# Layer-norm statistics for two graphs from one interleaved bn_stats, without bn_aggr

A Trainium2 kernel in raw Bass, reviewed for correctness before it was run.

## The reference

~~~python
import numpy as np
import jax
import jax.numpy as jnp
def _softmax(x, axis=-1):
    return jax.nn.softmax(x, axis=axis)
def _gelu(x):
    return jax.nn.gelu(x, approximate=True)
def _silu(x):
    return jax.nn.silu(x)
def _sigmoid(x):
    return jax.nn.sigmoid(x)
def _layernorm(x, axis=-1, eps=1e-05):
    m = jnp.mean(x, axis=axis, keepdims=True)
    v = jnp.var(x, axis=axis, keepdims=True)
    return (x - m) / jnp.sqrt(v + eps)
def _scatter_add(tgt, idx, src, axis=0):
    return tgt.at[idx].add(src)
def _segment_sum(src, seg, n):
    return jax.ops.segment_sum(src, seg, n)
kernel_name = 'mk_adj_resnorm_d2_adj_r2_c1d30c'
def setup_inputs(seed: int=0):
    np.random.seed(seed)
    _w = jnp.asarray
    def _rec_inputs():
        import jax
        import jax.numpy as jnp
        _gk = jax.random.key(seed)
        x = 7.22e-05 + 1 * jax.random.normal(jax.random.fold_in(_gk, 1), (64, 128, 256), jnp.float32)
        _w = (1.0 + jnp.arange(128, dtype=jnp.float32)) ** (-0.5)
        _w = _w / _w.mean()
        _pij = jnp.clip(0.03125 * _w[:, None] * _w[None, :], 0.0, 1.0)
        _a = jax.random.uniform(jax.random.fold_in(_gk, 2), (64, 128, 128)) < _pij
        _a = jnp.logical_or(_a, jnp.eye(128, dtype=bool))
        _af = _a.astype(jnp.float32)
        _af = _af * jax.random.uniform(jax.random.fold_in(_gk, 3), (64, 128, 128), jnp.float32, 0.05, 1)
        adj = _af
        _nm = jnp.ones((64, 128), dtype=bool)
        nodemask = jnp.where(_nm, 1.0, 0.0).astype(jnp.float32)
        return (x, adj, nodemask)
    x, adj, nodemask = _rec_inputs()
    def _L0_gnn_setup():
        import jax, jax.numpy as jnp
        import numpy as np
        B, N, IN_DIM, ATT_DIM = (2, 4096, 256, 256)
        key = jax.random.key(seed)
        k1, k2, k3, k4 = jax.random.split(key, 4)
        X = jax.random.normal(k1, (B, N, IN_DIM), dtype=jnp.float32)
        adj = jax.random.uniform(k2, (B, N, N), dtype=jnp.float32)
        mask = jnp.ones((B, N), dtype=jnp.float32)
        Wqk = jax.random.normal(k3, (IN_DIM, 2 * ATT_DIM), dtype=jnp.float32) / np.sqrt(IN_DIM)
        Wv = jax.random.normal(k4, (IN_DIM, IN_DIM), dtype=jnp.float32) / np.sqrt(IN_DIM)
        return {'X': X, 'adj': adj, 'mask': mask, 'Wqk': Wqk, 'Wv': Wv}
    _L0_gnn_all = _L0_gnn_setup()
    _L0_gnn_in = {k: v for k, v in _L0_gnn_all.items() if k in ('Wqk', 'Wv')}
    del _L0_gnn_all
    def _L1_gnn_setup():
        import jax, jax.numpy as jnp
        import numpy as np
        B, N, D = (8, 1024, 256)
        key = jax.random.key(seed)
        ks = jax.random.split(key, 8)
        scale = 0.5 / np.sqrt(D)
        x = jax.random.normal(ks[0], (B, N, D), dtype=jnp.float32)
        adj = jax.random.uniform(ks[1], (B, N, N), dtype=jnp.float32)
        Wq_w = jax.random.normal(ks[2], (D, D), dtype=jnp.float32) * scale
        Wk_w = jax.random.normal(ks[3], (D, D), dtype=jnp.float32) * scale
        Wv_w = jax.random.normal(ks[4], (D, D), dtype=jnp.float32) * scale
        Wq_b = jnp.zeros((D,), dtype=jnp.float32)
        Wk_b = jnp.zeros((D,), dtype=jnp.float32)
        Wv_b = jnp.zeros((D,), dtype=jnp.float32)
        return {'x': x, 'adj': adj, 'Wq_w': Wq_w, 'Wq_b': Wq_b, 'Wk_w': Wk_w, 'Wk_b': Wk_b, 'Wv_w': Wv_w, 'Wv_b': Wv_b}
    _L1_gnn_all = _L1_gnn_setup()
    _L1_gnn_in = {k: v for k, v in _L1_gnn_all.items() if k in ('Wq_w', 'Wq_b', 'Wk_w', 'Wk_b', 'Wv_w', 'Wv_b')}
    del _L1_gnn_all
    return {'x': x, 'adj': adj, 'nodemask': nodemask, 'L0_gnn_Wqk': _L0_gnn_in['Wqk'], 'L0_gnn_Wv': _L0_gnn_in['Wv'], 'L1_gnn_Wq_w': _L1_gnn_in['Wq_w'], 'L1_gnn_Wq_b': _L1_gnn_in['Wq_b'], 'L1_gnn_Wk_w': _L1_gnn_in['Wk_w'], 'L1_gnn_Wk_b': _L1_gnn_in['Wk_b'], 'L1_gnn_Wv_w': _L1_gnn_in['Wv_w'], 'L1_gnn_Wv_b': _L1_gnn_in['Wv_b']}
def reference(x, adj, nodemask, L0_gnn_Wqk, L0_gnn_Wv, L1_gnn_Wq_w, L1_gnn_Wq_b, L1_gnn_Wk_w, L1_gnn_Wk_b, L1_gnn_Wv_w, L1_gnn_Wv_b):
    import jax
    import jax.numpy as jnp
    def _L0_gnn_ref(X, adj, mask, Wqk, Wv):
        import jax, jax.numpy as jnp
        import numpy as np
        B, N, IN_DIM, ATT_DIM = (2, 4096, 256, 256)
        qk = X @ Wqk
        q, k = jnp.split(qk, 2, axis=-1)
        v = X @ Wv
        att_dim = q.shape[-1]
        inv_scale = 1.0 / jnp.sqrt(jnp.float32(att_dim))
        k_m = k * mask[:, :, None]
        agg = jnp.einsum('bij,bjd->bid', adj, k_m)
        w = inv_scale * mask * jnp.einsum('bid,bid->bi', q, agg)
        L = jax.nn.softmax(w, axis=1)[:, :, None] * v
        return L
    def _L1_gnn_ref(x, adj, Wq_w, Wq_b, Wk_w, Wk_b, Wv_w, Wv_b):
        import jax, jax.numpy as jnp
        import numpy as np
        B, N, D = (8, 1024, 256)
        query = jnp.einsum('bnd,od->bno', x, Wq_w) + Wq_b
        keyt = jnp.einsum('bnd,od->bno', x, Wk_w) + Wk_b
        value = jnp.einsum('bnd,od->bno', x, Wv_w) + Wv_b
        weight = jnp.einsum('bqd,bkd->bqk', query, keyt)
        weight = adj * jnp.exp(weight)
        weight = weight / jnp.sum(weight, axis=2, keepdims=True)
        return jnp.einsum('bqk,bkd->bqd', weight, value)
    x = _layernorm(x + _L0_gnn_ref(x, adj, nodemask, L0_gnn_Wqk, L0_gnn_Wv), axis=-1)
    x = _layernorm(x + _L1_gnn_ref(x, adj, L1_gnn_Wq_w, L1_gnn_Wq_b, L1_gnn_Wk_w, L1_gnn_Wk_b, L1_gnn_Wv_w, L1_gnn_Wv_b), axis=-1)
    return x
_drawn_inputs = setup_inputs
def setup_inputs(seed=0):
    import zlib
    import numpy as np
    out = dict(_drawn_inputs(seed))
    spreads = {'L1_gnn_Wq_b': (0.0, 0.1), 'L1_gnn_Wk_b': (0.0, 0.1), 'L1_gnn_Wv_b': (0.0, 0.1)}
    factors = {}
    for name, (base, spread) in spreads.items():
        noise = np.random.default_rng([zlib.crc32(name.encode()), seed]).standard_normal(out[name].shape)
        drawn = base * np.exp(spread * noise) if base else spread * noise
        out[name] = jnp.asarray(drawn.astype(out[name].dtype))
    for name, factor in factors.items():
        out[name] = (out[name] * factor).astype(out[name].dtype)
    return out
~~~

## The kernel before

This version passed the check below.

~~~python
from contextlib import ExitStack
import concourse.bass as bass
from concourse import mybir
F32 = mybir.dt.float32
F32R = mybir.dt.float32r
ALU = mybir.AluOpType
ACT = mybir.ActivationFunctionType
AX = mybir.AxisListType
GRAPHS, NODES, DIM = 64, 128, 256
HALVES = DIM // 128
PAIRS = GRAPHS // 2
PAIR_X = 2 * DIM
PAIR_N = 2 * NODES
ADJ_COLS = PAIR_N + 2
VAL_COLS = DIM + 2
EPS = 1e-5
ATT_SCALE = 1.0 / 16.0
P0_COLS = 4 * DIM + HALVES * DIM
P1_COLS = HALVES * (3 * DIM + 2)
WARM_UP = 5
LOOP_FROM, LOOP_TO, UNROLL = 4, 28, 4
FIRST, LAST = -2, PAIRS + 2
def exists(pair):
    return not isinstance(pair, int) or 0 <= pair < PAIRS
def build(nc, x_pairs, xt_pairs, adjt_pairs, params0, params1, value_bias, out_pairs):
    ctx = ExitStack()
    with ctx:
        def sb(name, shape, dt=F32):
            return ctx.enter_context(nc.sbuf_tensor(name, shape, dt))
        def sem(name):
            return ctx.enter_context(nc.semaphore(name))
        def sems(name, n):
            return [sem(f"{name}{i}") for i in range(n)]
        p0 = sb("p0", [128, P0_COLS])
        p1 = sb("p1", [128, P1_COLS])
        wqkT = p0[:, 0:4 * DIM].rearrange("p (t a) -> p t a", t=4)
        wv0 = p0[:, 4 * DIM:P0_COLS].rearrange("p (t a) -> p t a", t=HALVES)
        wq1, wk1 = (p1[:, n * HALVES * (DIM + 1):(n + 1) * HALVES * (DIM + 1)].rearrange("p (t a) -> p t a", t=HALVES)
                    for n in range(2))
        wv1T = p1[:, 2 * HALVES * (DIM + 1):P1_COLS].rearrange("p (t a) -> p t a", t=HALVES)
        bq, bk = wq1[:, :, DIM], wk1[:, :, DIM]
        bq_wide = sb("bq_wide", [128, HALVES, 128])
        bv_all = sb("bv_all", [128, DIM])
        ident = sb("ident", [128, 128])
        minus_half = sb("minus_half", [128, 4])
        w0_hi = sb("w0_hi", [128, HALVES, 2 * DIM], F32R)
        w0_lo = sb("w0_lo", [128, HALVES, 2 * DIM], F32R)
        at_hi = sb("at_hi", [128, HALVES, DIM], F32R)
        at_lo = sb("at_lo", [128, HALVES, DIM], F32R)
        wv1_hi = sb("wv1_hi", [128, HALVES, VAL_COLS], F32R)
        wv1_lo = sb("wv1_lo", [128, HALVES, VAL_COLS], F32R)
        z_bias = sb("z_bias", [128, HALVES])
        s_bias = sb("s_bias", [128, 1])
        x_raw = [sb(f"x_raw{i}", [128, PAIR_X]) for i in range(4)]
        adjt = [sb(f"adjt{i}", [128, ADJ_COLS]) for i in range(4)]
        xt_raw = [sb(f"xt_raw{i}", [128, PAIR_X]) for i in range(2)]
        xt_hi = [sb(f"xt_hi{i}", [128, HALVES, 2, 128], F32R) for i in range(2)]
        xt_lo = [sb(f"xt_lo{i}", [128, HALVES, 2, 128], F32R) for i in range(2)]
        x_hi = [sb(f"x_hi{i}", [128, PAIR_X], F32R) for i in range(2)]
        x_lo = [sb(f"x_lo{i}", [128, PAIR_X], F32R) for i in range(2)]
        adjm = sb("adjm", [128, PAIR_N])
        adjm_hi = [sb(f"adjm_hi{i}", [128, PAIR_N], F32R) for i in range(2)]
        adjm_lo = [sb(f"adjm_lo{i}", [128, PAIR_N], F32R) for i in range(2)]
        agg = sb("agg", [128, 2, DIM])
        w_col = sb("w_col", [128, 2])
        neg_max = sb("neg_max", [2, 1])
        exp_sum = sb("exp_sum", [2, 1])
        exp_row = sb("exp_row", [2, 128])
        inv_sum = sb("inv_sum", [2, 1])
        inv_diag = sb("inv_diag", [2, 2])
        p_col = sb("p_col", [128, 2])
        x1_sum = [sb(f"x1_sum{i}", [128, PAIR_X]) for i in range(2)]
        x1 = [sb(f"x1_{i}", [128, PAIR_X]) for i in range(2)]
        x1b = [sb(f"x1b{i}", [128, PAIR_X]) for i in range(2)]
        x1t = sb("x1t", [128, HALVES, 2, 128])
        x1t_hi = sb("x1t_hi", [128, HALVES, 2, 128], F32R)
        x1t_lo = sb("x1t_lo", [128, HALVES, 2, 128], F32R)
        z = sb("z", [128, HALVES, PAIR_N])
        val = sb("val", [128, 2, VAL_COLS])
        score_bias = sb("score_bias", [128, 2])
        exp_s = sb("exp_s", [128, PAIR_N])
        edge = sb("edge", [128, PAIR_N])
        den_inv = sb("den_inv", [128, 2])
        x2 = [sb(f"x2_{i}", [128, PAIR_X]) for i in range(4)]
        stats1 = sb("stats1", [128, 2, 6])
        stats2 = sb("stats2", [128, 2, 6])
        mean_var = sb("mean_var", [128, 4, 2])
        var_eps = sb("var_eps", [128, 4])
        rstd = sb("rstd", [128, 4])
        shift = sb("shift", [128, 4])
        ps = ctx.enter_context(nc.psum_tensor("ps", [128, 8, 512], F32))
        x1t_ps = ps[:, 0, :].rearrange("p (t g n) -> p t g n", t=HALVES, g=2)
        z_ps = ps[:, 0, :].rearrange("p (t n) -> p t n", t=HALVES)
        sum_ps = ps[:, 1:3, :]
        score_ps = ps[:, 1:3, 384:512]
        val_ps = ps[:, 3:5, :]
        y_ps = ps[:, 5:7, 0:DIM]
        agg_ps = ps[:, 5:7, DIM:2 * DIM]
        w_row_ps = ps[0:2, 5, 0:NODES]
        p_col_ps = ps[:, 6, 0:2]
        v0_ps = ps[:, 7, :].rearrange("p (g d) -> p g d", g=2)
        m0_ps = ps[:, 1:3, 0:DIM]
        at_ps = ps[:, 3:5, 0:DIM + 1]
        bias_ps = ps[:, 1, 256:256 + HALVES + 1]
        wqk_loaded, wv0_loaded, params1_loaded, bv_loaded = sem("wqk_loaded"), sem("wv0_loaded"), sem("params1_loaded"), sem("bv_loaded")
        x_loaded, adj_loaded, xt_loaded = sems("x_loaded", 4), sems("adj_loaded", 4), sems("xt_loaded", 2)
        out_stored = sems("out_stored", 4)
        ident_zeroed, ident_ready, consts_ready = sem("ident_zeroed"), sem("ident_ready"), sem("consts_ready")
        bq_widened = sem("bq_widened")
        m0_done, at_done, bias_done = sem("m0_done"), sem("at_done"), sem("bias_done")
        m0_hi_done, m0_lo_done, wv0_hi_done, wv0_lo_done = sem("m0_hi_done"), sem("m0_lo_done"), sem("wv0_hi_done"), sem("wv0_lo_done")
        wv1_hi_done, wv1_lo_done, at_hi_done, at_lo_done = sem("wv1_hi_done"), sem("wv1_lo_done"), sem("at_hi_done"), sem("at_lo_done")
        biases_ready = sem("biases_ready")
        y_done = sems("y_done", 2)
        x1t_done, w_row_done, p_col_done, v0_done = sem("x1t_done"), sem("w_row_done"), sem("p_col_done"), sem("v0_done")
        sum_done, z_done, val_done, score_done = sem("sum_done"), sem("z_done"), sem("val_done"), sem("score_done")
        xt_hi_done, x_hi_done, adjm_hi_done = sem("xt_hi_done"), sem("x_hi_done"), sem("adjm_hi_done")
        agg_copied = sems("agg_copied", 2)
        x1t_copied, row_exp_done, z_copied = sem("x1t_copied"), sem("row_exp_done"), sem("z_copied")
        val_copied, score_exp_done, x1_done, out_done = sem("val_copied"), sem("score_exp_done"), sem("x1_done"), sem("out_done")
        w_done = sems("w_done", 2)
        row_max_done, inv_sum_done, inv_diag_done, p_copied = sem("row_max_done"), sem("inv_sum_done"), sem("inv_diag_done"), sem("p_copied")
        x1_sum_done, stats1_done, x1t_hi_done, x1t_lo_done = sem("x1_sum_done"), sem("stats1_done"), sem("x1t_hi_done"), sem("x1t_lo_done")
        score_bias_done, edge_done, den_inv_done = sem("score_bias_done"), sem("edge_done"), sem("den_inv_done")
        x2_done, stats2_done = sem("x2_done"), sem("stats2_done")
        norms_ready = sem("norms_ready")
        mean_var_done, var_eps_done, shift_done = sem("mean_var_done"), sem("var_eps_done"), sem("shift_done")
        first_xt_lo_done, first_x_lo_done = sem("first_xt_lo_done"), sem("first_x_lo_done")
        xt_lo_done, adjm_done, adjm_lo_done = sem("xt_lo_done"), sem("adjm_done"), sem("adjm_lo_done")
        x1b_done, rstd_done = sem("x1b_done"), sem("rstd_done")
        def graph(g, width=DIM):
            return slice(g * width, (g + 1) * width)
        def transfers4(u, r):
            return 4 * (u - r % 4) + 16
        def transfers2(u, r):
            return 8 * (u - r % 2) + 16
        def norms(t):
            return t + 2
        def slots(eng, slot):
            for t in range(FIRST, LOOP_FROM):
                slot(t, t)
            with eng.Fori(LOOP_FROM, LOOP_TO - UNROLL + 1, UNROLL) as base:
                for j in range(UNROLL):
                    slot(base + j, LOOP_FROM + j)
            for t in range(LOOP_TO, LAST + 1):
                slot(t, t)
        block = ctx.enter_context(nc.Block())
        @block.sync
        def _(sp):
            def load_x(u, r):
                sp.dma_start(x_raw[r % 4][:, :], x_pairs[u]).then_inc(x_loaded[r % 4], 16)
            def load_xt(u, r):
                sp.dma_start(xt_raw[r % 2][:, :], xt_pairs[u]).then_inc(xt_loaded[r % 2], 16)
            def load_adj(u, r):
                sp.dma_start(adjt[r % 4][:, :], adjt_pairs[u]).then_inc(adj_loaded[r % 4], 16)
            def slot(t, r):
                if exists(t + 3) and exists(t - 1):
                    sp.wait_ge(edge_done, t)
                    load_adj(t + 3, r + 3)
                if exists(t + 4) and exists(t + 2):
                    if r + 2 == 0:
                        sp.wait_ge(first_xt_lo_done, 1)
                    else:
                        sp.wait_ge(xt_lo_done, t + 2)
                    load_xt(t + 4, r + 4)
                if exists(t + 4) and exists(t):
                    sp.wait_ge(x1_sum_done, t + 1)
                    load_x(t + 4, r + 4)
                if exists(t - 3):
                    sp.wait_ge(out_done, t - 2)
                    sp.dma_start(out_pairs[t - 3], x2[(r - 3) % 4][:, :]).then_inc(out_stored[(r - 3) % 4], 16)
            sp.dma_start(p0[:, 0:4 * DIM], params0[:, 0:4 * DIM]).then_inc(wqk_loaded, 16)
            for u in range(2):
                load_adj(u, u)
                load_xt(u, u)
                load_x(u, u)
                if u == 0:
                    sp.dma_start(p0[:, 4 * DIM:P0_COLS], params0[:, 4 * DIM:P0_COLS]).then_inc(wv0_loaded, 16)
                    sp.dma_start(p1[:, :], params1).then_inc(params1_loaded, 16)
                    sp.dma_start(bv_all[:, :], value_bias.partition_broadcast(128)).then_inc(bv_loaded, 16)
            for u in range(2, 4):
                load_adj(u, u)
                load_x(u, u)
            for q in out_stored:
                sp.sem_inc(q, 16)
            slots(sp, slot)
            for q in out_stored:
                sp.wait_ge(q, 16 + 16 * PAIRS // 4)
        @block.gpsimd
        def _(pool):
            def mask_adj(u, r):
                pool.wait_ge(adj_loaded[r % 4], transfers4(u, r))
                if exists(u - 1):
                    pool.wait_ge(adjm_lo_done, u)
                a = adjt[r % 4]
                nc.gpsimd.tensor_tensor(
                    adjm[:, :].rearrange("p (g n) -> p g n", g=2),
                    a[:, 0:PAIR_N].rearrange("p (g n) -> p g n", g=2),
                    a[:, PAIR_N:ADJ_COLS].unsqueeze(2).broadcast_to([128, 2, NODES]), ALU.mult)\
                    .then_inc(adjm_done, 1)
            def split_adjm(u, r):
                pool.wait_ge(adjm_hi_done, u + 1)
                nc.gpsimd.tensor_tensor(adjm_lo[r % 2][:, :], adjm[:, :],
                                        adjm_hi[r % 2][:, :].bitcast(F32), ALU.subtract).then_inc(adjm_lo_done, 1)
            def slot(t, r):
                if exists(t + 3):
                    pool.wait_ge(xt_hi_done, t + 4)
                    nc.gpsimd.tensor_tensor(
                        xt_lo[(r + 3) % 2][:, :, :, :].rearrange("p t g n -> p (t g n)"), xt_raw[(r + 3) % 2][:, :],
                        xt_hi[(r + 3) % 2][:, :, :, :].rearrange("p t g n -> p (t g n)").bitcast(F32), ALU.subtract)\
                        .then_inc(xt_lo_done, 1)
                if exists(t + 3):
                    mask_adj(t + 3, r + 3)
                if exists(t + 1) or exists(t - 2):
                    pool.wait_ge(var_eps_done, norms(t))
                    if exists(t):
                        pool.wait_ge(x1_done, t + 1)
                    if exists(t - 3):
                        pool.wait_ge(out_done, t - 2)
                    nc.gpsimd.tensor_tensor(rstd[:, :], var_eps[:, :], minus_half[:, :], ALU.pow).then_inc(rstd_done, 1)
                if exists(t + 3) and r + 3 >= 2:
                    pool.wait_ge(x_hi_done, t + 4)
                    nc.gpsimd.tensor_tensor(x_lo[(r + 3) % 2][:, :], x_raw[(r + 3) % 4][:, :],
                                            x_hi[(r + 3) % 2][:, :].bitcast(F32), ALU.subtract)
                if exists(t + 3):
                    split_adjm(t + 3, r + 3)
                if r == -2:
                    pool.wait_ge(wv1_hi_done, 1)
                    nc.gpsimd.tensor_tensor(wv1_lo[:, :, 0:DIM], wv1T, wv1_hi[:, :, 0:DIM].bitcast(F32), ALU.subtract)\
                        .then_inc(wv1_lo_done, 1)
                if exists(t):
                    pool.wait_ge(x1_done, t + 1)
                    if isinstance(t, int) and t == 0:
                        pool.wait_ge(bv_loaded, 16)
                    nc.gpsimd.tensor_tensor(
                        x1b[r % 2][:, :].rearrange("p (g d) -> p g d", g=2),
                        x1[r % 2][:, :].rearrange("p (g d) -> p g d", g=2),
                        bv_all[:, :].unsqueeze(1).broadcast_to([128, 2, DIM]), ALU.add).then_inc(x1b_done, 1)
            nc.gpsimd.memset(ident[:, :], 0.0).then_inc(ident_zeroed, 1)
            nc.gpsimd.memset(minus_half[:, :], -0.5)
            nc.gpsimd.memset(wv1_hi[:, :, DIM:VAL_COLS].bitcast(F32), 0.0)
            nc.gpsimd.memset(wv1_lo[:, :, DIM:VAL_COLS].bitcast(F32), 0.0)
            nc.gpsimd.memset(val[:, :, DIM:DIM + 1], 1.0)
            nc.gpsimd.memset(val[:, :, DIM + 1:VAL_COLS], 0.0).then_inc(consts_ready, 1)
            pool.wait_ge(ident_zeroed, 1)
            nc.gpsimd.affine_select(out=ident[:, :], in_=ident[:, :], compare_op=ALU.not_equal, fill=1.0, base=0,
                                    pattern=[[-1, 128]], channel_multiplier=1).then_inc(ident_ready, 1)
            pool.wait_ge(consts_ready, 1)
            mask_adj(0, 0)
            split_adjm(0, 0)
            slots(pool, slot)
        @block.scalar
        def _(act):
            def copy_agg(u, g):
                act.wait_ge(y_done[g], u + 1)
                if exists(u - 1):
                    act.wait_ge(w_done[g], u)
                nc.scalar.copy(agg[:, g, :], agg_ps[:, g, :]).then_inc(agg_copied[g], 1)
            def split_xt(u, r):
                act.wait_ge(xt_loaded[r % 2], transfers2(u, r))
                if exists(u - 2):
                    act.wait_ge(v0_done, u - 1)
                nc.scalar.copy(xt_hi[r % 2][:, :, :, :].rearrange("p t g n -> p (t g n)"),
                               xt_raw[r % 2][:, :]).then_inc(xt_hi_done, 1)
            def split_x(u, r):
                act.wait_ge(x_loaded[r % 4], transfers4(u, r))
                nc.scalar.copy(x_hi[r % 2][:, :], x_raw[r % 4][:, :]).then_inc(x_hi_done, 1)
            def split_adjm(u, r):
                act.wait_ge(adjm_done, u + 1)
                nc.scalar.copy(adjm_hi[r % 2][:, :], adjm[:, :]).then_inc(adjm_hi_done, 1)
            def norm(out, in_, first, done):
                for g in range(2):
                    n = first + g
                    last = nc.scalar.activation(out[:, graph(g)], in_[:, graph(g)], ACT.Identity,
                                                bias=shift[:, n:n + 1], scale=rstd[:, n:n + 1])
                last.then_inc(done, 1)
            def slot(t, r):
                if exists(t - 1):
                    act.wait_ge(score_done, t)
                    act.wait_ge(score_bias_done, t)
                    if exists(t - 2):
                        act.wait_ge(edge_done, t - 1)
                    for g in range(2):
                        last = nc.scalar.activation(exp_s[:, graph(g, NODES)], score_ps[:, g, :], ACT.Exp,
                                                    bias=score_bias[:, g:g + 1])
                    last.then_inc(score_exp_done, 1)
                if exists(t):
                    act.wait_ge(x1t_done, t + 1)
                    nc.scalar.copy(x1t[:, :, :, :], x1t_ps).then_inc(x1t_copied, 1)
                if exists(t + 3):
                    split_xt(t + 3, r + 3)
                if exists(t + 2):
                    copy_agg(t + 2, 0)
                if exists(t + 3):
                    split_x(t + 3, r + 3)
                if exists(t + 2):
                    copy_agg(t + 2, 1)
                if r == -2:
                    act.wait_ge(consts_ready, 1)
                    act.wait_ge(at_done, 1)
                    nc.scalar.copy(wv1_hi[:, :, DIM], at_ps[:, :, DIM])
                    nc.scalar.copy(at_hi[:, :, :], at_ps[:, :, 0:DIM]).then_inc(at_hi_done, 1)
                if exists(t - 3):
                    act.wait_ge(shift_done, norms(t) - 1)
                    norm(x2[(r - 3) % 4], x2[(r - 3) % 4], 2, out_done)
                if exists(t + 3):
                    split_adjm(t + 3, r + 3)
                if exists(t):
                    act.wait_ge(z_done, t + 1)
                    if r == 0:
                        act.wait_ge(biases_ready, 1)
                    for m in range(HALVES):
                        last = nc.scalar.activation(z[:, m, :], z_ps[:, m, :], ACT.Identity, bias=z_bias[:, m:m + 1])
                    last.then_inc(z_copied, 1)
                if exists(t + 2):
                    act.wait_ge(row_max_done, t + 3)
                    nc.scalar.activation(exp_row[:, :], w_row_ps, ACT.Exp, bias=neg_max[:, 0:1],
                                         accum_out=exp_sum[:, 0:1]).then_inc(row_exp_done, 1)
                if r == -2:
                    act.wait_ge(params1_loaded, 16)
                    nc.scalar.copy(wv1_hi[:, :, 0:DIM], wv1T).then_inc(wv1_hi_done, 1)
                if exists(t + 1):
                    act.wait_ge(shift_done, norms(t))
                    if exists(t - 1):
                        act.wait_ge(x1b_done, t)
                    norm(x1[(r + 1) % 2], x1_sum[(r + 1) % 2], 0, x1_done)
                if exists(t):
                    act.wait_ge(val_done, t + 1)
                    nc.scalar.copy(val[:, :, 0:DIM], val_ps[:, :, 0:DIM]).then_inc(val_copied, 1)
            split_adjm(0, 0)
            split_xt(0, 0)
            split_x(0, 0)
            for m in range(HALVES):
                act.wait_ge(m0_done, m + 1)
                nc.scalar.activation(w0_hi[:, m, 0:DIM], m0_ps[:, m, :], ACT.Copy, scale=ATT_SCALE).then_inc(m0_hi_done, 1)
            act.wait_ge(wv0_loaded, 16)
            nc.scalar.copy(w0_hi[:, :, DIM:2 * DIM], wv0).then_inc(wv0_hi_done, 1)
            slots(act, slot)
        @block.vector
        def _(dve):
            def weight(u, r, g):
                dve.wait_ge(agg_copied[g], u + 1)
                if exists(u - 1):
                    dve.wait_ge(w_row_done, u)
                nc.vector.tensor_tensor_reduce(agg[:, g, :], y_ps[:, g, :], agg[:, g, :],
                                               adjt[r % 4][:, PAIR_N + g:PAIR_N + g + 1], 0.0, ALU.mult, ALU.add,
                                               w_col[:, g:g + 1]).then_inc(w_done[g], 1)
            def split_x(u, r):
                dve.wait_ge(x_hi_done, u + 1)
                nc.vector.tensor_tensor(x_lo[r % 2][:, :], x_raw[r % 4][:, :], x_hi[r % 2][:, :].bitcast(F32),
                                        ALU.subtract).then_inc(first_x_lo_done, 1)
            def slot(t, r):
                if exists(t + 1):
                    dve.wait_ge(v0_done, t + 2)
                    if exists(t - 1):
                        dve.wait_ge(x1_done, t)
                    dve.wait_ge(p_copied, t + 2)
                    for g in range(2):
                        last = nc.vector.scalar_tensor_tensor(
                            out=x1_sum[(r + 1) % 2][:, graph(g)], in0=v0_ps[:, g, :], scalar=p_col[:, g:g + 1],
                            in1=x_raw[(r + 1) % 4][:, graph(g)], op0=ALU.mult, op1=ALU.add)
                    last.then_inc(x1_sum_done, 1)
                if exists(t - 1):
                    dve.wait_ge(score_exp_done, t)
                    if exists(t - 2):
                        dve.wait_ge(sum_done, t - 1)
                    nc.vector.tensor_tensor(edge[:, :], exp_s[:, :], adjt[(r - 1) % 4][:, 0:PAIR_N], ALU.mult)\
                        .then_inc(edge_done, 1)
                if exists(t):
                    dve.wait_ge(x1t_copied, t + 1)
                    nc.vector.tensor_copy(x1t_hi[:, :, :, :], x1t[:, :, :, :]).then_inc(x1t_hi_done, 1)
                if exists(t):
                    dve.wait_ge(x1t_hi_done, t + 1)
                    nc.vector.tensor_tensor(x1t_lo[:, :, :, :], x1t[:, :, :, :], x1t_hi[:, :, :, :].bitcast(F32),
                                            ALU.subtract).then_inc(x1t_lo_done, 1)
                if exists(t + 1):
                    dve.wait_ge(x1_sum_done, t + 2)
                    for g in range(2):
                        last = nc.vector.bn_stats(stats1[:, g, :], x1_sum[(r + 1) % 2][:, graph(g)])
                    last.then_inc(stats1_done, 1)
                if exists(t + 1) or exists(t - 2):
                    dve.wait_ge(norms_ready, 1)
                    if exists(t):
                        dve.wait_ge(shift_done, norms(t) - 1)
                    if exists(t + 1):
                        dve.wait_ge(stats1_done, t + 2)
                    if exists(t - 2):
                        dve.wait_ge(stats2_done, t - 1)
                    for g in range(2):
                        if exists(t + 1):
                            last = nc.vector.bn_aggr(mean_var[:, g, :], stats1[:, g, :])
                        if exists(t - 2):
                            last = nc.vector.bn_aggr(mean_var[:, 2 + g, :], stats2[:, g, :])
                    last.then_inc(mean_var_done, 1)
                    dve.wait_ge(mean_var_done, norms(t))
                    nc.vector.tensor_scalar(var_eps[:, :], mean_var[:, :, 1], EPS, None, ALU.add).then_inc(var_eps_done, 1)
                if exists(t + 2):
                    for g in range(2):
                        weight(t + 2, r + 2, g)
                if exists(t - 1):
                    dve.wait_ge(sum_done, t)
                    nc.vector.reciprocal(den_inv[:, :], sum_ps[:, :, DIM]).then_inc(den_inv_done, 1)
                    dve.wait_ge(x1b_done, t)
                    dve.wait_ge(out_stored[(r - 1) % 4], transfers4(t - 1, r - 1))
                    dve.wait_ge(den_inv_done, t)
                    for g in range(2):
                        last = nc.vector.scalar_tensor_tensor(
                            out=x2[(r - 1) % 4][:, graph(g)], in0=sum_ps[:, g, 0:DIM], scalar=den_inv[:, g:g + 1],
                            in1=x1b[(r - 1) % 2][:, graph(g)], op0=ALU.mult, op1=ALU.add)
                    last.then_inc(x2_done, 1)
                if exists(t + 1) or exists(t - 2):
                    dve.wait_ge(rstd_done, norms(t))
                    nc.vector.scalar_tensor_tensor(out=shift[:, :], in0=mean_var[:, :, 0], scalar=-1.0, in1=rstd[:, :],
                                                   op0=ALU.mult, op1=ALU.mult).then_inc(shift_done, 1)
                if exists(t + 2):
                    dve.wait_ge(w_row_done, t + 3)
                    nc.vector.tensor_reduce(neg_max[:, :], w_row_ps, AX.X, ALU.max, negate=True).then_inc(row_max_done, 1)
                if r == -2:
                    split_x(1, 1)
                if r == -1:
                    dve.wait_ge(at_hi_done, 1)
                    nc.vector.tensor_tensor(wv1_lo[:, :, DIM], at_ps[:, :, DIM], wv1_hi[:, :, DIM].bitcast(F32), ALU.subtract)
                    nc.vector.tensor_tensor(at_lo[:, :, :], at_ps[:, :, 0:DIM], at_hi[:, :, :].bitcast(F32), ALU.subtract)\
                        .then_inc(at_lo_done, 1)
                if exists(t + 2):
                    dve.wait_ge(row_exp_done, t + 3)
                    nc.vector.reciprocal(inv_sum[:, :], exp_sum[:, :]).then_inc(inv_sum_done, 1)
                    dve.wait_ge(inv_sum_done, t + 3)
                    nc.vector.tensor_scalar(inv_diag[:, :], ident[0:2, 0:2], inv_sum[:, 0:1], None, ALU.mult)\
                        .then_inc(inv_diag_done, 1)
                if r == -1:
                    dve.wait_ge(bias_done, 1)
                    nc.vector.tensor_copy(z_bias[:, :], bias_ps[:, 0:HALVES])
                    nc.vector.tensor_copy(s_bias[:, :], bias_ps[:, HALVES:HALVES + 1]).then_inc(biases_ready, 1)
                    dve.wait_ge(biases_ready, 1)
                if exists(t - 1):
                    dve.wait_ge(x2_done, t)
                    for g in range(2):
                        last = nc.vector.bn_stats(stats2[:, g, :], x2[(r - 1) % 4][:, graph(g)])
                    last.then_inc(stats2_done, 1)
                if exists(t + 2):
                    dve.wait_ge(p_col_done, t + 3)
                    if exists(t + 1):
                        dve.wait_ge(x1_sum_done, t + 2)
                    nc.vector.tensor_copy(p_col[:, :], p_col_ps).then_inc(p_copied, 1)
                if exists(t):
                    dve.wait_ge(val_copied, t + 1)
                    nc.vector.tensor_scalar(score_bias[:, :], val_ps[:, :, DIM], s_bias[:, 0:1], None, ALU.add)\
                        .then_inc(score_bias_done, 1)
            nc.vector.memset(mean_var[:, :, :], 1.0).then_inc(norms_ready, 1)
            dve.wait_ge(xt_hi_done, 1)
            nc.vector.tensor_tensor(xt_lo[0][:, :, :, :].rearrange("p t g n -> p (t g n)"), xt_raw[0][:, :],
                                    xt_hi[0][:, :, :, :].rearrange("p t g n -> p (t g n)").bitcast(F32), ALU.subtract)\
                .then_inc(first_xt_lo_done, 1)
            split_x(0, 0)
            for m in range(HALVES):
                dve.wait_ge(m0_hi_done, m + 1)
                nc.vector.scalar_tensor_tensor(
                    out=w0_lo[:, m, 0:DIM], in0=m0_ps[:, m, :], scalar=ATT_SCALE,
                    in1=w0_hi[:, m, 0:DIM].bitcast(F32), op0=ALU.mult, op1=ALU.subtract).then_inc(m0_lo_done, 1)
            dve.wait_ge(wv0_hi_done, 1)
            nc.vector.tensor_tensor(w0_lo[:, :, DIM:2 * DIM], wv0, w0_hi[:, :, DIM:2 * DIM].bitcast(F32), ALU.subtract)\
                .then_inc(wv0_lo_done, 1)
            dve.wait_ge(params1_loaded, 16)
            nc.vector.tensor_copy(bq_wide[:, :, :], bq.unsqueeze(2).broadcast_to([128, HALVES, 128])).then_inc(bq_widened, 1)
            dve.wait_ge(norms_ready, 1)
            dve.wait_ge(ident_ready, 1)
            slots(dve, slot)
        @block.tensor
        def _(pe):
            def split_product(out, parts):
                for n, (s_hi, s_lo, m_hi, m_lo) in enumerate(parts):
                    nc.tensor.matmul(out, s_hi, m_hi, start=(n == 0), stop=False)
                    nc.tensor.matmul(out, s_hi, m_lo, start=False, stop=False)
                    mm = nc.tensor.matmul(out, s_lo, m_hi, start=False, stop=(n == len(parts) - 1))
                return mm
            def layer0(u, r, g):
                pe.wait_ge(adjm_lo_done, u + 1)
                if exists(u - 1):
                    pe.wait_ge(w_done[g], u)
                    pe.wait_ge(p_copied, u)
                if r < 2:
                    pe.wait_ge(first_xt_lo_done, 1)
                    pe.wait_ge(first_x_lo_done, u + 1)
                n = graph(g, NODES)
                split_product(agg_ps[:, g, :], [(adjm_hi[r % 2][:, n], adjm_lo[r % 2][:, n],
                                                 x_hi[r % 2][:, graph(g)], x_lo[r % 2][:, graph(g)])])
                if r == 0:
                    pe.wait_ge(m0_lo_done, HALVES)
                split_product(y_ps[:, g, :], [(xt_hi[r % 2][:, k, g, :], xt_lo[r % 2][:, k, g, :],
                                               w0_hi[:, k, 0:DIM], w0_lo[:, k, 0:DIM]) for k in range(HALVES)])\
                    .then_inc(y_done[g], 1)
            def fold_scores():
                pe.wait_ge(params1_loaded, 16)
                for m in range(HALVES):
                    for k in range(HALVES):
                        mm = nc.tensor.matmul(at_ps[:, m, :], wk1[:, k, m * 128:(m + 1) * 128], wq1[:, k, :],
                                              start=(k == 0), stop=(k == HALVES - 1))
                mm.then_inc(at_done, 1)
            def fold_biases():
                for m in range(HALVES):
                    for k in range(HALVES):
                        nc.tensor.matmul(bias_ps[:, m:m + 1], wq1[:, k, m * 128:(m + 1) * 128], bk[:, k:k + 1],
                                         start=(k == 0), stop=(k == HALVES - 1))
                pe.wait_ge(bq_widened, 1)
                for k in range(HALVES):
                    mm = nc.tensor.matmul(bias_ps[:, HALVES:HALVES + 1], bq_wide[:, k, :], bk[:, k:k + 1],
                                          start=(k == 0), stop=(k == HALVES - 1))
                mm.then_inc(bias_done, 1)
            def slot(t, r):
                if exists(t):
                    pe.wait_ge(x1_done, t + 1)
                    if exists(t - 1):
                        pe.wait_ge(z_copied, t)
                    for g in range(2):
                        for k in range(HALVES):
                            c = g * DIM + k * 128
                            mm = nc.tensor.transpose(x1t_ps[:, k, g, :], x1[r % 2][:, c:c + 128], ident[:, :])
                    mm.then_inc(x1t_done, 1)
                if exists(t + 2):
                    for g in range(2):
                        layer0(t + 2, r + 2, g)
                if r == -2:
                    fold_scores()
                if r == -1:
                    fold_biases()
                if exists(t - 1):
                    pe.wait_ge(edge_done, t)
                    pe.wait_ge(val_copied, t)
                    for g in range(2):
                        mm = nc.tensor.matmul(sum_ps[:, g, 0:VAL_COLS], edge[:, graph(g, NODES)], val[:, g, :],
                                              start=True, stop=True)
                    mm.then_inc(sum_done, 1)
                if exists(t):
                    pe.wait_ge(x1t_lo_done, t + 1)
                    if r == 0:
                        pe.wait_ge(at_lo_done, 1)
                        pe.wait_ge(wv1_lo_done, 1)
                        pe.wait_ge(biases_ready, 1)
                    for m in range(HALVES):
                        c = slice(m * 128, (m + 1) * 128)
                        mm = split_product(z_ps[:, m, :], [(
                            at_hi[:, k, c], at_lo[:, k, c], x1t_hi[:, k, :, :].rearrange("p g n -> p (g n)"),
                            x1t_lo[:, k, :, :].rearrange("p g n -> p (g n)")) for k in range(HALVES)])
                    mm.then_inc(z_done, 1)
                    for g in range(2):
                        mm = split_product(val_ps[:, g, 0:VAL_COLS], [(
                            x1t_hi[:, k, g, :], x1t_lo[:, k, g, :], wv1_hi[:, k, :], wv1_lo[:, k, :])
                            for k in range(HALVES)])
                    mm.then_inc(val_done, 1)
                if exists(t + 2):
                    for g in range(2):
                        pe.wait_ge(w_done[g], t + 3)
                    nc.tensor.transpose(w_row_ps, w_col[:, :], ident[:, :]).then_inc(w_row_done, 1)
                    if r + 2 == 0:
                        pe.wait_ge(wv0_lo_done, 1)
                    if exists(t + 1):
                        pe.wait_ge(x1_sum_done, t + 2)
                    for g in range(2):
                        mm = split_product(v0_ps[:, g, :], [(
                            xt_hi[r % 2][:, k, g, :], xt_lo[r % 2][:, k, g, :],
                            w0_hi[:, k, DIM:2 * DIM], w0_lo[:, k, DIM:2 * DIM]) for k in range(HALVES)])
                    mm.then_inc(v0_done, 1)
                for g in range(2):
                    if exists(t):
                        if g == 0:
                            pe.wait_ge(z_copied, t + 1)
                            if exists(t - 1):
                                pe.wait_ge(x2_done, t)
                        for k in range(HALVES):
                            mm = nc.tensor.matmul(score_ps[:, g, :], z[:, k, graph(g, NODES)], x1t[:, k, g, :],
                                                  start=(k == 0), stop=(k == HALVES - 1))
                        if g == 1:
                            mm.then_inc(score_done, 1)
                    if g == 0 and exists(t + 2):
                        pe.wait_ge(inv_diag_done, t + 3)
                        nc.tensor.matmul(p_col_ps, exp_row[:, :], inv_diag[:, :], start=True, stop=True)\
                            .then_inc(p_col_done, 1)
            pe.wait_ge(ident_ready, 1)
            for _ in range(WARM_UP):
                nc.tensor.matmul(ps[:, 0, 0:128], ident[:, :], ident[:, :], start=True, stop=True)
            pe.wait_ge(wqk_loaded, 16)
            for m in range(HALVES):
                for k in range(HALVES):
                    mm = nc.tensor.matmul(m0_ps[:, m, :], wqkT[:, k, m * 128:(m + 1) * 128], wqkT[:, 2 + k, :],
                                          start=(k == 0), stop=(k == HALVES - 1))
                mm.then_inc(m0_done, 1)
            slots(pe, slot)
def kernel(**inputs):
    import numpy as np
    import concourse.bacc as bacc
    from concourse.bass_utils import run_bass_kernel_spmd
    a = {name: np.asarray(value) for name, value in inputs.items()}
    def rows(w):
        return w.reshape(-1, 128, w.shape[-1]).transpose(1, 0, 2).reshape(128, -1)
    x = a["x"].reshape(PAIRS, 2, NODES, HALVES, 128)
    adjt = a["adj"].reshape(PAIRS, 2, NODES, NODES).transpose(0, 3, 1, 2).reshape(PAIRS, NODES, PAIR_N)
    mask = a["nodemask"].reshape(PAIRS, 2, NODES).transpose(0, 2, 1)
    arrays = {
        "x_pairs": x.transpose(0, 2, 1, 3, 4).reshape(PAIRS, NODES, PAIR_X),
        "xt_pairs": x.transpose(0, 4, 3, 1, 2).reshape(PAIRS, 128, PAIR_X),
        "adjt_pairs": np.concatenate([adjt, mask], axis=2),
        "params0": np.concatenate([rows(a["L0_gnn_Wqk"].T), rows(a["L0_gnn_Wv"])], axis=1),
        "params1": np.concatenate([rows(np.concatenate([a["L1_gnn_Wq_w"], a["L1_gnn_Wq_b"][:, None]], axis=1)),
                                   rows(np.concatenate([a["L1_gnn_Wk_w"], a["L1_gnn_Wk_b"][:, None]], axis=1)),
                                   rows(a["L1_gnn_Wv_w"].T)], axis=1),
        "value_bias": a["L1_gnn_Wv_b"],
    }
    arrays = {name: np.ascontiguousarray(value) for name, value in arrays.items()}
    nc = bacc.Bacc("TRN2", target_bir_lowering=False, num_devices=1)
    args = [nc.dram_tensor(name, value.shape, F32, kind="ExternalInput").ap() for name, value in arrays.items()]
    out = nc.dram_tensor("out_pairs", (PAIRS, NODES, PAIR_X), F32, kind="ExternalOutput").ap()
    build(nc, *args, out)
    result = run_bass_kernel_spmd(nc, [arrays], core_ids=[0]).results[0]["out_pairs"]
    return result.reshape(PAIRS, NODES, 2, DIM).transpose(0, 2, 1, 3).reshape(GRAPHS, NODES, DIM)
~~~

## The change

The change shortens the Vector engine's layer-norm work. One `bn_stats` reads a pair's two graphs interleaved, so its even and odd statistics become the two graphs' own count, mean and summed squared deviation. `bn_aggr` and its semaphore go away: the variance comes from `stats[:, :, 2]` scaled by `1.0 / DIM` in the same instruction that adds `EPS`, and the mean is read straight from `stats[:, :, 1]`. Rows 0 and 1 of the shared `stats` tile serve the first norm, rows 2 and 3 the second.

~~~diff
--- before.py
+++ after.py
@@ -81,11 +81,9 @@
         exp_s = sb("exp_s", [128, PAIR_N])
         edge = sb("edge", [128, PAIR_N])
         den_inv = sb("den_inv", [128, 2])
         x2 = [sb(f"x2_{i}", [128, PAIR_X]) for i in range(4)]
-        stats1 = sb("stats1", [128, 2, 6])
-        stats2 = sb("stats2", [128, 2, 6])
-        mean_var = sb("mean_var", [128, 4, 2])
+        stats = sb("stats", [128, 4, 3])
         var_eps = sb("var_eps", [128, 4])
         rstd = sb("rstd", [128, 4])
         shift = sb("shift", [128, 4])
         ps = ctx.enter_context(nc.psum_tensor("ps", [128, 8, 512], F32))
@@ -123,9 +121,9 @@
         x1_sum_done, stats1_done, x1t_hi_done, x1t_lo_done = sem("x1_sum_done"), sem("stats1_done"), sem("x1t_hi_done"), sem("x1t_lo_done")
         score_bias_done, edge_done, den_inv_done = sem("score_bias_done"), sem("edge_done"), sem("den_inv_done")
         x2_done, stats2_done = sem("x2_done"), sem("stats2_done")
         norms_ready = sem("norms_ready")
-        mean_var_done, var_eps_done, shift_done = sem("mean_var_done"), sem("var_eps_done"), sem("shift_done")
+        var_eps_done, shift_done = sem("var_eps_done"), sem("shift_done")
         first_xt_lo_done, first_x_lo_done = sem("first_xt_lo_done"), sem("first_x_lo_done")
         xt_lo_done, adjm_done, adjm_lo_done = sem("xt_lo_done"), sem("adjm_done"), sem("adjm_lo_done")
         x1b_done, rstd_done = sem("x1b_done"), sem("rstd_done")
         def graph(g, width=DIM):
@@ -348,8 +346,11 @@
             def split_x(u, r):
                 dve.wait_ge(x_hi_done, u + 1)
                 nc.vector.tensor_tensor(x_lo[r % 2][:, :], x_raw[r % 4][:, :], x_hi[r % 2][:, :].bitcast(F32),
                                         ALU.subtract).then_inc(first_x_lo_done, 1)
+            def both_stats(first, source):
+                return nc.vector.bn_stats(stats[:, first:first + 2, :].rearrange("p g s -> p (g s)"),
+                                          source[:, :].rearrange("p (g d) -> p d g", g=2))
             def slot(t, r):
                 if exists(t + 1):
                     dve.wait_ge(v0_done, t + 2)
                     if exists(t - 1):
@@ -374,27 +375,19 @@
                     nc.vector.tensor_tensor(x1t_lo[:, :, :, :], x1t[:, :, :, :], x1t_hi[:, :, :, :].bitcast(F32),
                                             ALU.subtract).then_inc(x1t_lo_done, 1)
                 if exists(t + 1):
                     dve.wait_ge(x1_sum_done, t + 2)
-                    for g in range(2):
-                        last = nc.vector.bn_stats(stats1[:, g, :], x1_sum[(r + 1) % 2][:, graph(g)])
-                    last.then_inc(stats1_done, 1)
+                    if exists(t):
+                        dve.wait_ge(shift_done, norms(t) - 1)
+                    both_stats(0, x1_sum[(r + 1) % 2]).then_inc(stats1_done, 1)
                 if exists(t + 1) or exists(t - 2):
                     dve.wait_ge(norms_ready, 1)
-                    if exists(t):
-                        dve.wait_ge(shift_done, norms(t) - 1)
                     if exists(t + 1):
                         dve.wait_ge(stats1_done, t + 2)
                     if exists(t - 2):
                         dve.wait_ge(stats2_done, t - 1)
-                    for g in range(2):
-                        if exists(t + 1):
-                            last = nc.vector.bn_aggr(mean_var[:, g, :], stats1[:, g, :])
-                        if exists(t - 2):
-                            last = nc.vector.bn_aggr(mean_var[:, 2 + g, :], stats2[:, g, :])
-                    last.then_inc(mean_var_done, 1)
-                    dve.wait_ge(mean_var_done, norms(t))
-                    nc.vector.tensor_scalar(var_eps[:, :], mean_var[:, :, 1], EPS, None, ALU.add).then_inc(var_eps_done, 1)
+                    nc.vector.tensor_scalar(var_eps[:, :], stats[:, :, 2], 1.0 / DIM, EPS, ALU.mult, ALU.add)\
+                        .then_inc(var_eps_done, 1)
                 if exists(t + 2):
                     for g in range(2):
                         weight(t + 2, r + 2, g)
                 if exists(t - 1):
@@ -409,9 +402,9 @@
                             in1=x1b[(r - 1) % 2][:, graph(g)], op0=ALU.mult, op1=ALU.add)
                     last.then_inc(x2_done, 1)
                 if exists(t + 1) or exists(t - 2):
                     dve.wait_ge(rstd_done, norms(t))
-                    nc.vector.scalar_tensor_tensor(out=shift[:, :], in0=mean_var[:, :, 0], scalar=-1.0, in1=rstd[:, :],
+                    nc.vector.scalar_tensor_tensor(out=shift[:, :], in0=stats[:, :, 1], scalar=-1.0, in1=rstd[:, :],
                                                    op0=ALU.mult, op1=ALU.mult).then_inc(shift_done, 1)
                 if exists(t + 2):
                     dve.wait_ge(w_row_done, t + 3)
                     nc.vector.tensor_reduce(neg_max[:, :], w_row_ps, AX.X, ALU.max, negate=True).then_inc(row_max_done, 1)
@@ -434,11 +427,9 @@
                     nc.vector.tensor_copy(s_bias[:, :], bias_ps[:, HALVES:HALVES + 1]).then_inc(biases_ready, 1)
                     dve.wait_ge(biases_ready, 1)
                 if exists(t - 1):
                     dve.wait_ge(x2_done, t)
-                    for g in range(2):
-                        last = nc.vector.bn_stats(stats2[:, g, :], x2[(r - 1) % 4][:, graph(g)])
-                    last.then_inc(stats2_done, 1)
+                    both_stats(2, x2[(r - 1) % 4]).then_inc(stats2_done, 1)
                 if exists(t + 2):
                     dve.wait_ge(p_col_done, t + 3)
                     if exists(t + 1):
                         dve.wait_ge(x1_sum_done, t + 2)
@@ -446,9 +437,9 @@
                 if exists(t):
                     dve.wait_ge(val_copied, t + 1)
                     nc.vector.tensor_scalar(score_bias[:, :], val_ps[:, :, DIM], s_bias[:, 0:1], None, ALU.add)\
                         .then_inc(score_bias_done, 1)
-            nc.vector.memset(mean_var[:, :, :], 1.0).then_inc(norms_ready, 1)
+            nc.vector.memset(stats[:, :, :], 1.0).then_inc(norms_ready, 1)
             dve.wait_ge(xt_hi_done, 1)
             nc.vector.tensor_tensor(xt_lo[0][:, :, :, :].rearrange("p t g n -> p (t g n)"), xt_raw[0][:, :],
                                     xt_hi[0][:, :, :, :].rearrange("p t g n -> p (t g n)").bitcast(F32), ALU.subtract)\
                 .then_inc(first_xt_lo_done, 1)
~~~

## The check

The check is the build for the chip, then a run in the instruction-level simulator with its race detector on. The run must end, and the outputs must be finite and agree with the reference within bounds. The ways it can end:

A. it passes
B. a data race: two accesses to the same memory (SBUF, PSUM or DRAM) that nothing orders, a PSUM bank conflict among them
C. a semaphore race: a wait that different increments can meet, or an increment or clear that is not ordered with a wait and can change what the wait sees
D. deadlock or hang: instructions wait on each other for ever, whether the build finds the cycle, the simulator stops, or the run times out
E. NaN or inf turns up in an output or on the way
F. wrong values: finite, but they differ from the reference by more than the check allows
G. a read of memory that was never written or still holds another tile's data, or an access out of bounds
H. the build refuses the kernel: no space, an operand or instruction that the hardware rules do not allow, or a check of the builder such as low-precision accumulation
I. the chip stops the program with an error

## The review, before the run

**Layout and numerics.** `"p (g d) -> p d g"` visits d0g0, d0g1, d1g0 and so on, so even elements are graph 0 and odd elements are graph 1. There are 512 elements, 256 per parity. The output view flattens two rows of three into six contiguous values. If `bn_stats` emits (count, mean, count·variance) for evens and then odds, column 1 is the mean and column 2 times 1/256 is the variance. The remaining doubt is whether the builder and simulator flatten a two-dimensional free pattern in that order.

**Initialisation.** `memset(stats, 1.0)` covers rows 2 and 3 until slot 1 writes them. The preamble's `dve.wait_ge(norms_ready, 1)` precedes `slots`, so the first `both_stats(0, ...)` is ordered after the memset.

**Counts.**
- `stats1_done` rises once per slot from t=-1, so t+2 matches.
- `stats2_done` rises once per slot from t=1, so slot t's wait for t-1 is met by the previous slot.
- `var_eps_done` and `shift_done` rise once per slot for t=-1..33, matching `norms(t)`.
- `mean_var_done` has no remaining user. No wait is left without a producer.

**Rows 0 and 1.** The previous slot's `shift` reads them. `dve.wait_ge(shift_done, norms(t) - 1)` stands before `both_stats(0, ...)` for t=0..30, which is every rewrite. Safe.

**Column 2 of rows 2 and 3.** `var_eps` reads it. Pool's `pow` waits for `var_eps_done`, and DVE waits for `rstd_done` before `shift`. The later `both_stats(2, ...)` therefore follows that read. Safe.

**`rstd`, `var_eps`, `shift`.** Pool still waits for `x1_done` and `out_done` before rewriting `rstd`. Those imply the previous `shift` and its ACT readers are done.

**Column 1 of rows 2 and 3: least trust.** Previously `stats2` was consumed by `bn_aggr`, and `mean_var_done` was awaited before `stats2` was rewritten. Now `shift` reads `in0=stats[:, :, 1]`, all four rows, and later in the same slot `both_stats(2, x2[(r - 1) % 4])` overwrites rows 2 and 3. The only wait attached to that write is `dve.wait_ge(x2_done, t)`. Its producer stands before `shift`, so it proves nothing about the read.

For t=1..29 an indirect path closes it. After `shift`, DVE issues the `neg_max` reduce, ACT's `exp_row` waits for `row_max_done`, and DVE waits for `row_exp_done`. It also waits for its own `inv_sum_done`. A later DVE instruction's increment implies earlier ones finished; the passing kernel relies on the same rule on Pool, where `x_lo` has no increment and `adjm_lo_done` vouches for it.

All of that sits under `if exists(t + 2)`. At t=30, t+2=32 and the block vanishes. DVE then runs `shift`, the already satisfied `x2_done` wait, and `both_stats(2, ...)`. Slots 31 and 32 are the same. No semaphore orders this read before this write; only issue order on one engine does.

The Trainium skill's VectorE page warns that back-to-back DVE instructions are not a visibility fence, but its measured cases are read-after-write. Write-after-read on an in-order engine is likely harmless in data, so values should be right. The question is whether the detector excuses it.

The old code guards this pattern explicitly: `mask_adj` waits for `adjm_lo_done` on Pool, a wait that only protects Pool's own earlier read of `adjm`. The moved `shift_done` wait on rows 0 and 1 is the same kind. That suggests same-engine write-after-read counts. A `shift_done` wait for `norms(t)` before `both_stats(2, ...)` would settle it.

**Deadlock.** The added wait is on the previous slot's `shift`, already issued by DVE and dependent on nothing later. Safe.

Chances: A 0.40, B 0.46, C 0.01, D 0.01, E 0.01, F 0.05, G 0.01, H 0.05, I 0.00.

Forecast: B

## The result

The version failed with a data race.

~~~text
RaceCondition: Single-core race (core 0)
WRITE(stats) without proper synchronization with prior op READ(stats) which is DVE instruction #669, but this WRITE is only synchronized with DVE instructions through #668.
Prior Instruction I-1487 : DVE TensorScalarPtr wait:S[rstd_done]>=32 out=[dt.float32@shift_set:[[4, 128], [1, 4]]] in=[dt.float32@stats_set+1:[[12, 128], [3, 4]], -1, dt.float32@rstd_set:[[4, 128], [1, 4]]] op0=AluOpType.mult reverse0=False op1=AluOpType.mult reverse1=False apply_transpose=False is_tensor_scalar_addr=False is_scalar_tensor_tensor=True is_tensor_tensor_scan=False negate_second_output=False  update:S[shift_done]++1
Current Instruction I-1489 : DVE BNStats wait:S[x2_done]>=30 out=[dt.float32@stats_set+6:[[12, 128], [1, 6]]] in=[dt.float32@x2_1_set:[[512, 128], [1, 256], [256, 2]]]  update:S[stats2_done]++1
~~~

## The repair

A later version passed the same check. Against the failing version:

~~~diff
--- before.py
+++ after.py
@@ -428,6 +428,7 @@
                     dve.wait_ge(biases_ready, 1)
                 if exists(t - 1):
                     dve.wait_ge(x2_done, t)
+                    dve.wait_ge(shift_done, norms(t))
                     both_stats(2, x2[(r - 1) % 4]).then_inc(stats2_done, 1)
                 if exists(t + 2):
                     dve.wait_ge(p_col_done, t + 3)
~~~

## Why

The fault is a write-after-read on rows 2 and 3 of `stats`, both sides on the Vector engine. The read is the `shift` instruction, `in0=stats[:, :, 1]`, which takes column 1 of all four rows. The write is `both_stats(2, x2[(r - 1) % 4])`, which comes later in the same slot.

In code order, slot t issues the two `x2` instructions, the second carrying `x2_done`. It then issues `shift`, carrying `shift_done`, and then, when `exists(t + 2)` holds, the softmax block. After that it waits with `dve.wait_ge(x2_done, t)` and issues the `bn_stats`. The producer of `x2_done` stands before `shift`, so that wait cannot cover the read.

Up to slot 29 the block under `exists(t + 2)` closes the gap by accident. There DVE waits for `inv_sum_done`, which one of its own instructions after `shift` increments. At t=30, t+2 is 32, which is `PAIRS`, and the block is gone.

The message names exactly that slot.
- `wait:S[rstd_done]>=32` is `norms(30)`.
- `wait:S[x2_done]>=30` is t=30.
- `x2_1_set` is `x2[29 % 4]`.
- `stats_set+1:[[12, 128], [3, 4]]` is column 1 of four rows. `stats_set+6` with six elements is rows 2 and 3.

"Only synchronized with DVE instructions through #668" fits the code: the instruction directly before `shift` (#669) is the second `x2` one, which raises `x2_done`. By the code, slots 31 and 32 have the same gap. The run stopped at the first, so they were not reached.

The earlier version did not have this gap. `shift` read `mean_var`, while `bn_stats` wrote `stats2`, whose reader `bn_aggr` had been waited for through `mean_var_done`. Removing `bn_aggr` made `shift` a direct reader of the statistics. The change moved the `shift_done` guard in front of `both_stats(0, ...)` only, which protects rows 0 and 1 against the previous slot. Rows 2 and 3 are rewritten in the slot of the read itself and got no guard.

The repair is one line, `dve.wait_ge(shift_done, norms(t))`, before the second statistics write. The slot's own `shift` makes the `norms(t)`-th increment, 32 at t=30, so the write now follows a completed read. This is a real ordering, not a silenced check. It cannot hang: `exists(t - 1)` holds for t=1..32, and in all of these `exists(t + 1) or exists(t - 2)` holds too, so `shift` has always been issued earlier on the same engine.

Nothing else changed between the failing and the passing version. The interleaved layout of `bn_stats`, the `1.0 / DIM` scale, the memset and the moved guard are all kept in the version that passed, and its run shows that the values agree with the reference within the check's bounds. The evidence does not settle whether a wait in slots 30 to 32 alone would do (not run).

## On a chip

Nothing shown settles harm on a chip: the Trainium skill's VectorE page measures stale data for same-engine read-after-write without a semaphore, not for write-after-read. Harm looks unlikely from the code, since the engine's queue is in order (the skill's TensorE page), `shift` reads only four elements per partition, and the final statistics depend on 512 elements per partition. That is inference, so on the evidence only the checker is known to object.

## The review in hindsight

The review was right, and it named the mechanism and the first bad slot. The deciding step was asking who produces the value that the write waits for: "Its producer stands before `shift`, so it proves nothing about the read." It then checked whether some other wait covers the gap and found that cover conditional: "At t=30, t+2=32 and the block vanishes." The message's `S[x2_done]>=30` and `S[rstd_done]>=32` confirm that slot.

What stayed open was whether the detector counts a write-after-read on one engine. The review leaned on the existing guard of `adjm` on Pool and on the moved `shift_done` wait, and left 0.40 on a pass. The code held another of the same kind, on the Vector engine itself: before `nc.vector.tensor_copy(p_col[:, :], p_col_ps)` it waits for `x1_sum_done`, which is raised by the engine's own earlier read of `p_col`. Waits such as that of `weight` for `w_row_done` do not bear on the point, since they protect another engine's read. The fix it proposed is the repair that passed.

## What to carry to other kernels

When an intermediate buffer is removed, its later readers become readers of the source buffer, so list every rewrite of that source again and look before each for a wait that cannot be met until the new, later read has finished. A wait that is met by a producer standing before the read does not show that the read has finished, and here the race detector did not accept issue order on the Vector engine as a substitute for a write after a read. Repeat the check for the first and last trips of a pipeline, where conditional blocks drop out and take accidental ordering with them.
